# A change to a kernel

A Trainium2 kernel in raw Bass. Each change is traced through the code before it is run; then its result is given, and at the end why.

## The inputs

From the reference program:

~~~python
kernel_name = 'mk_seq_preln_d1_jaxref_r8_926a77'
_drawn_inputs = setup_inputs
def setup_inputs(seed: int=0):
    np.random.seed(seed)
    _w = jnp.asarray
    def _L0_attn_setup():
        import jax, jax.numpy as jnp
        import numpy as np
        HIDDEN = 256
        HEADS = 32
        HEAD_DIM = HIDDEN // HEADS
        MAX_POS = 64
        TABLE = 2 * MAX_POS - 1
        def _rel_bias(rel_pos, seq_len):
            pos = jnp.arange(seq_len)
            rel = pos[None, :] - pos[:, None] + (MAX_POS - 1)
            rel = jnp.clip(rel, 0, TABLE - 1)
            return rel_pos[rel].mean(axis=-1)
        key = jax.random.key(seed)
        k = jax.random.split(key, 6)
        B, S = (16, 64)
        return {'hidden_states': jax.random.normal(k[0], (B, S, HIDDEN), dtype=jnp.float32), 'wq': jax.random.normal(k[1], (HIDDEN, HIDDEN), dtype=jnp.float32) * 0.02, 'wk': jax.random.normal(k[2], (HIDDEN, HIDDEN), dtype=jnp.float32) * 0.02, 'wv': jax.random.normal(k[3], (HIDDEN, HIDDEN), dtype=jnp.float32) * 0.02, 'wo': jax.random.normal(k[4], (HIDDEN, HIDDEN), dtype=jnp.float32) * 0.02, 'rel_pos': jax.random.normal(k[5], (TABLE, HEAD_DIM), dtype=jnp.float32)}
    _L0_attn_in = _L0_attn_setup()
    def _L0_ffn_setup():
        import jax, jax.numpy as jnp
        import numpy as np
        GROUP_SIZE = 64
        def ternary_quant(w_fp32, g=GROUP_SIZE):
            w = w_fp32.astype(jnp.bfloat16)
            w_g = w.reshape(-1, g)
            scale = jnp.clip(jnp.mean(jnp.abs(w_g), axis=-1, keepdims=True), 1e-08, None)
            q = jnp.clip(jnp.round(w_g / scale), -1, 1)
            w_hat = (q * scale).reshape(w.shape)
            return w + jax.lax.stop_gradient(w_hat - w)
        def rms_norm(x):
            eps = jnp.finfo(x.dtype).eps.astype(jnp.float32)
            xf = x.astype(jnp.float32)
            inv = jax.lax.rsqrt(jnp.mean(xf * xf, axis=-1, keepdims=True) + eps)
            return (xf * inv).astype(x.dtype)
        key = jax.random.key(seed)
        k1, k2, k3 = jax.random.split(key, 3)
        B, S, D = (2, 256, 256)
        H = 4 * D
        x = jax.random.normal(k1, (B, S, D), dtype=jnp.float32).astype(jnp.bfloat16)
        w_gate_up = jax.random.normal(k2, (2 * H, D), dtype=jnp.float32) * 0.02
        w_proj = jax.random.normal(k3, (D, H), dtype=jnp.float32) * 0.02
        return {'x': x, 'w_gate_up': w_gate_up, 'w_proj': w_proj}
    _L0_ffn_in = _L0_ffn_setup()
    _d = {'L0_attn_hidden_states': _L0_attn_in['hidden_states'], 'L0_attn_wq': _L0_attn_in['wq'], 'L0_attn_wk': _L0_attn_in['wk'], 'L0_attn_wv': _L0_attn_in['wv'], 'L0_attn_wo': _L0_attn_in['wo'], 'L0_attn_rel_pos': _L0_attn_in['rel_pos'], 'L0_ffn_w_gate_up': _L0_ffn_in['w_gate_up'], 'L0_ffn_w_proj': _L0_ffn_in['w_proj']}
    _x0 = _d['L0_attn_hidden_states']
    _d['L0_attn_hidden_states'] = jax.random.normal(jax.random.fold_in(jax.random.key(seed), 1), (8, 512, 256), dtype=_x0.dtype)
    del _x0
    return _d
def setup_inputs(seed=0):
    import zlib
    import numpy as np
    out = dict(_drawn_inputs(seed))
    spreads = {}
    factors = {'L0_attn_wq': 8.0,
     'L0_attn_wk': 8.0,
     'L0_attn_wv': 8.0,
     'L0_attn_wo': 8.0,
     'L0_attn_rel_pos': 8.0}
    for name, (base, spread) in spreads.items():
        noise = np.random.default_rng([zlib.crc32(name.encode()), seed]).standard_normal(out[name].shape)
        drawn = base * np.exp(spread * noise) if base else spread * noise
        out[name] = jnp.asarray(drawn.astype(out[name].dtype))
    for name, factor in factors.items():
        out[name] = (out[name] * factor).astype(out[name].dtype)
    return out
~~~

## The kernel

This version passes the check below. Parts that the changes do not touch are left out, as marked.

~~~python
import concourse.bass as bass
from concourse import mybir
from contextlib import ExitStack
F32 = mybir.dt.float32
BF16 = mybir.dt.bfloat16
F16 = mybir.dt.float16
ALU = mybir.AluOpType
ACT = mybir.ActivationFunctionType
AX = mybir.AxisListType
P = 128
B, S, D = 8, 512, 256
H, HD = 32, 8
T = S // P
C = D // P
GH = 4
GB = H // GH
NG = B * GB
# ... lines 18 to 24 left out
PARTS = 3
# ... lines 26 to 31 left out
FT = 2 * FF // P
# ... lines 33 to 36 left out
NT = B * T
FIRST_BANKS = (0, 1, 4, 5)
R0 = S - MAX_POS
N_GU = FT // 4
# ... lines 41 to 48 left out
def least(q, step, u, n):
    return q * step + u >= n if isinstance(q, int) else True
def below(q, step, u, n, count):
    return q * step + u + n < count if isinstance(q, int) else True
# ... lines 53 to 68 left out
def build(nc, x, wq_t, wk_t, wv_t, wo_t, rel, rel_rev, w_gu, w_p, eye, anti, hot_c, far_hi, far_lo, key_rows, out):
    with ExitStack() as ctx:
# ... lines 71 to 77 left out
        d["ctx_scr"] = scratch("ctx_scr", [B * H, HD, S], F32)
        d["inv_scr"] = scratch("inv_scr", [B * H, S], F32)
        for name in ("wq", "wk", "wv", "wo"):
            d[name] = sb(name, [P, C, D])
# ... lines 82 to 88 left out
        d["w_hat_p"] = sb("w_hat_p", [P, C, FF], BF16)
        d["w_guT"] = sb("w_guT", [P, C, 2 * FF], BF16)
        d["w_pT"] = sb("w_pT", [P, FF // P, D], BF16)
        d["ps"] = ctx.enter_context(nc.psum_tensor("ps", [P, 8, S], F32))
# ... lines 93 to 135 left out
def build_projections(nc, d, x, wq_t, wk_t, wv_t, wo_t, rel, rel_rev, w_gu, w_p, eye, anti, hot_c,
                      far_hi, far_lo, key_rows):
    ps, v_all = d["ps"], d["v_all"]
    WB = 3 * D
    NQ = WB // QG
    with ExitStack() as ctx:
# ... lines 142 to 147 left out
        xnT = sb("xnT", [P, 2, C, S])
# ... lines 149 to 201 left out
        v_done = sem("v_done")
# ... lines 203 to 208 left out
        flip_done = sem("flip_done")
        flip_copied = sem("flip_copied")
# ... lines 211 to 217 left out
        def transposes(pe, q, u):
# ... lines 219 to 222 left out
            for c in range(C):
# ... lines 224 to 226 left out
        with nc.Block() as block:
            @block.sync
            def _(sp):
# ... lines 230 to 276 left out
                def body(q, u):
                    b = 2 * q + u
                    if below(q, 2, u, 2, B):
                        load(q + 1, u)
                    if isinstance(q, int) and b >= B - 2:
                        for a in range(4):
                            sp.wait_ge(parts_out[a], 16 * PARTS)
                        load_operands(sp, d, b - (B - 2), b - (B - 2))
# ... lines 285 to 291 left out
                    if below(q, 2, u, 2, B):
                        load_raw(q + 1, u)
                    if isinstance(q, int) and b == 0:
                        shifted_rows()
                    if isinstance(q, int) and b == 1:
                        static_rows()
                span(sp, B, 2, body)
            @block.gpsimd
            def _(pool):
# ... lines 301 to 323 left out
                def body(q, u):
                    reset()
                    if below(q, 2, u, 1, B):
                        roots(q + u, 1 - u)
                    ternary(q, u)
                span(pool, B, 2, body)
            @block.vector
            def _(dve):
# ... lines 332 to 376 left out
                def split_qk(q, u, a, step):
# ... lines 378 to 383 left out
                    elif step == 1:
                        landed("rest")
                        mark(nc.vector.tensor_copy(split[:, a, 1, :], rest[:, v, :]), "second part")
                    else:
                        landed("second part")
# ... lines 389 to 412 left out
                norm(0, 0)
                bias_means()
                def body(q, u):
                    if not (isinstance(q, int) and q == 0 and u == 0):
                        reset()
                    more = below(q, 2, u, 1, B)
                    if more:
                        moments(q + u, 1 - u)
                    if least(q, 2, u, 1):
                        dve.wait_ge(parts_ready, 4 * (2 * q + u))
                    if more:
                        step_of_signs = lambda step: signs(q, u, step)
                    else:
                        step_of_signs = lambda step: None
                        for step in range(5):
                            signs(q, u, step)
                    split_qk(q, u, 0, 0)
                    step_of_signs(0)
                    split_qk(q, u, 0, 1)
                    step_of_signs(1)
                    split_qk(q, u, 0, 2)
                    if more:
                        norm(q + u, 1 - u)
                    split_qk(q, u, 1, 0)
                    step_of_signs(2)
                    split_qk(q, u, 1, 1)
                    step_of_signs(3)
                    split_qk(q, u, 1, 2)
                    dve.wait_ge(parts_ready, 4 * (2 * q + u) + 1)
                    split_qk(q, u, 2, 0)
                    step_of_signs(4)
                    split_qk(q, u, 2, 1)
                    dve.wait_ge(parts_ready, 4 * (2 * q + u) + 2)
                    split_qk(q, u, 3, 0)
                    split_qk(q, u, 2, 2)
                    split_qk(q, u, 3, 1)
                    split_qk(q, u, 3, 2)
                    if isinstance(q, int) and 2 * q + u == 1:
                        far_bias()
                span(dve, B, 2, body)
                dve.wait_ge(v_copied, T * B)
                nc.vector.memset(ps[:, 6, :], 0.0)
            @block.scalar
            def _(act):
                def copy_T(q, u):
                    b = 2 * q + u
                    for c in range(C):
                        act.wait_ge(xT_done, 2 * b + c + 1)
                        nc.scalar.copy(xnT[:, u, c, :], ps[:, c, :]).then_inc(xT_copied, 1)
                def raw(q, u):
                    b = 2 * q + u
                    act.wait_ge(raw_in[u], 32 * q + 32)
                    if least(q, 2, u, 1):
                        act.wait_ge(sign_ready, b)
                    if least(q, 2, u, 2):
                        act.wait_ge(hat_ready, b - 1)
                    nc.scalar.copy(w_bf[:, u], w_raw[:, u, :]).then_inc(raw_parts, 1)
                    nc.scalar.activation(w_abs[:], w_raw[:, u, :], ACT.Abs).then_inc(raw_parts, 1)
                    nc.scalar.activation(w_sgn[:], w_raw[:, u, :], ACT.Sign).then_inc(raw_parts, 1)
                def bias_rows(step):
                    left, middle, right = slice(0, R0), slice(R0, R0 + TABLE), slice(R0 + TABLE, EXT)
                    if step == 0:
                        act.wait_ge(beta_ready, 1)
                        nc.scalar.copy(ext[:, left], beta[:, 0, 0:1].broadcast_to([1, R0]))
                        nc.scalar.copy(ext[:, middle], beta[:, 0, :])
                        nc.scalar.copy(ext[:, right], beta[:, 0, TABLE - 1:TABLE].broadcast_to([1, EXT - R0 - TABLE]))
                    elif step == 1:
                        nc.scalar.copy(ext_parts[:, :, left], beta_parts[:, :, 0:1].broadcast_to([1, PARTS, R0]))
                    elif step == 2:
                        nc.scalar.copy(ext_parts[:, :, middle], beta_parts[:])
                        nc.scalar.copy(ext_parts[:, :, right],
                                       beta_parts[:, :, TABLE - 1:TABLE].broadcast_to([1, PARTS, EXT - R0 - TABLE]))
                    else:
                        nc.scalar.copy(ends[:, 0, :], beta_parts[:, :, 0])
                        nc.scalar.copy(ends[:, 1, :], beta_parts[:, :, TABLE - 1]).then_inc(ext_ready, 1)
                def turned_table():
                    for n in range(4):
                        act.wait_ge(flip_done, n // 2 + 1)
                        nc.scalar.copy(toepf[:, HALF * n:HALF * n + HALF],
                                       ps[:, 6 + n % 2, D:D + HALF]).then_inc(flip_copied, 1)
# ... lines 493 to 499 stand in the diff
                        nc.scalar.copy(d["bias_q"][row:row + 32, qt, lo:hi], toepf[row:row + 32, base + lo:base + hi])
                copy_T(0, 0)
                raw(0, 0)
                def body(q, u):
                    b = 2 * q + u
                    for a in range(4):
                        act.wait_ge(qk_done, 4 * b + a + 1)
                        if least(q, 2, u, 1):
                            act.wait_ge(parts_out[a], 16 * PARTS * b)
                        nc.scalar.activation(split[:, a, 0, :], ps[:, 2 + a, :], ACT.Copy,
# ... lines 510 to 524 stand in the diff
                span(act, B, 2, body)
            @block.tensor
            def _(pe):
                pe.wait_ge(id_in, 16)
                transposes(pe, 0, 0)
                pe.wait_ge(wts_in, 64)
                def body(q, u):
                    b = 2 * q + u
                    pe.wait_ge(xT_copied, 2 * b + 2)
                    for a in range(4):
                        w = d[("wq", "wk")[a // 2]]
                        if least(q, 2, u, 1):
                            pe.wait_ge(parts_ready, 4 * b + a - 3)
                        for c in range(C):
                            last = nc.tensor.matmul(ps[:, 2 + a, :], w[:, c, P * (a % 2):P * (a % 2) + P],
                                                    xnT[:, u, c, :], start=(c == 0), stop=(c == C - 1))
                        last.then_inc(qk_done, 1)
                    if below(q, 2, u, 1, B):
                        transposes(pe, q + u, 1 - u)
                    for t in range(T):
                        if least(q, 2, u, 1) or t >= 2:
                            pe.wait_ge(v_copied, 4 * b + t - 1)
                        for c in range(C):
# ... lines 548 to 554 stand in the diff
                        for n in range(4):
                            if n == 2:
                                pe.wait_ge(flip_copied, 2)
                            last = nc.tensor.matmul(ps[:, 6 + n % 2, D:D + HALF], anti32[:],
                                                    toep[:, HALF * n:HALF * n + HALF], start=True, stop=True)
                            if n % 2:
                                last.then_inc(flip_done, 1)
                span(pe, B, 2, body)
def ahead(q, u, n):
    return q + (u + n) // NBUF, (u + n) % NBUF
def feed_forward(nc, d, x, out, ctx):
    ps, w_guT, w_pT = d["ps"], d["w_guT"], d["w_pT"]
    NF = FF // P
    def sb(name, shape, dt=F32):
        return ctx.enter_context(nc.sbuf_tensor(name, shape, dt))
    def sem(name):
        return ctx.enter_context(nc.semaphore(name))
    cT = sb("cT", [P, 4, C, P])
    inv_sums = sb("inv_sums", [P, 4, C, P])
    xr = sb("xr", [P, 4, D])
    y = sb("y", [P, 4, D])
    ys = sb("ys", [P, D])
    x_hl = sb("x_hl", [P, 2, 2, D], F16)
    x_T = sb("x_T", [P, 2, 4, P], F16)
    sil = sb("sil", [P, FF])
    hh = sb("hh", [P, 2, FF])
    squares = sb("squares", [P, FF])
    sq_sum = sb("sq_sum", [P, 2])
    h_hi = sb("h_hi", [P, 2, FF], F16)
    h_lo = sb("h_lo", [P, 2, FF], F16)
    h_T = sb("h_T", [P, 2, NF, P], F16)
    o_sb = sb("o_sb", [P, 2, D])
    stats = sb("stats2", [P, 6])
    mean_var = sb("mean_var2", [P, 2, 2])
    consts = sb("consts2", [P, 4])
    var_eps = sb("var_eps2", [P, 1])
    root = sb("root", [P, 1])
    rstd = sb("rstd2", [P, 2])
    ms_eps = sb("ms_eps", [P, 1])
    inv = sb("inv", [P, 2])
    in_done = [sem(f"tile_in{u}") for u in range(4)]
    own = sem("ffn_own")
    pool_own = sem("ffn_pool_own")
    var_ready = sem("var_ready2")
    rstd_ready = sem("rstd_ready2")
    c_ready = sem("c_ready")
    wo_done = sem("wo_done")
    y_ready = sem("y_ready")
    xs_ready = sem("xs_ready")
    xt_done = sem("xt_done")
    xt_copied = sem("xt_copied")
    gate_done = sem("gate_done")
    up_done = sem("up_done")
    silu_done = sem("silu_done")
    h_ready = sem("h_ready")
    sq_done = sem("sq_done")
    inv_ready = sem("inv_ready")
    hi_ready = sem("hi_ready")
    lo_ready = sem("lo_ready")
    ht_done = sem("ht_done")
    ht_copied = sem("ht_copied")
    down_done = sem("down_done")
    o_ready = sem("o_ready")
    o_out = [sem("o_out0"), sem("o_out1")]
    wo_ps = ps[:, 0, 0:D]
    down_ps = ps[:, 1, D:2 * D]
    x_ps = ps[:, 1, 0:D].bitcast(F16).rearrange("p (j i) -> p j i", i=P)
    h_ps = [ps[:, 6 + a, :].bitcast(F16).rearrange("p (j i) -> p j i", i=P) for a in range(2)]
    def sync(sp):
        def load(q, u):
            if least(q, 4, u, 4):
                sp.wait_ge(y_ready, 4 * q + u - 3)
            for c in range(C):
                heads = d["ctx_scr"][bass.ds(H * q + (H // C) * c, H // C)]
                sp.dma_start(cT[:, u, c, :], heads[:, :, P * u:P * u + P]).then_inc(in_done[u], 16)
                inv = d["inv_scr"][bass.ds(H * q + (H // C) * c, H // C), P * u:P * u + P]
                sp.dma_start(inv_sums[:, u, c, :], inv.unsqueeze(1).broadcast_to([H // C, HD, P])
                             ).then_inc(in_done[u], 16)
            sp.dma_start(xr[:, u, :], x[q, P * u:P * u + P, :]).then_inc(in_done[u], 16)
        def store(q, u):
# ... lines 635 to 638 left out
        def others(all_stored):
            def body(q, u):
                if below(q, 4, u, 4, NT):
                    if not isinstance(q, int):
# ... lines 643 to 678 left out
    def vector(dve):
# ... lines 680 to 734 left out
        def others(last_inverses):
            def body(q, u):
                reset()
                hidden(q, u)
                if isinstance(q, int) and 4 * q + u == 0:
# ... lines 740 to 791 left out
    def tensor(pe):
        def project(q, u):
# ... lines 794 to 797 left out
            for c in range(C):
                last = nc.tensor.matmul(wo_ps, cT[:, u, c, :], d["wo"][:, c, :],
                                        start=(c == 0), stop=(c == C - 1))
            last.then_inc(wo_done, 1)
        def transpose_x(q, u):
# ... lines 803 to 808 left out
            for a in range(2):
                for c in range(C):
# ... lines 811 to 825 left out
        def transpose_h(q, u):
            t = 4 * q + u
            for a, (part, ready) in enumerate(((h_hi, hi_ready), (h_lo, lo_ready))):
# ... lines 829 to 831 left out
                for j in range(NF):
                    last = nc.tensor.transpose(h_ps[a][:, j, :], part[:, u % 2, P * j:P * j + P], d["id_16"][:])
# ... lines 834 to 851 left out
        def others(banks_free):
            def body(q, u):
# ... lines 854 to 856 left out
                if isinstance(q, int) and 4 * q + u == 1:
# ... lines 858 to 869 left out
def attention(nc, d, ctx, next_stage):
    ps, v_all, bias_q, hot, near_t = d["ps"], d["v_all"], d["bias_q"], d["hot"], d["near_t"]
# ... lines 872 to 912 left out
    def sync(sp):
# ... lines 914 to 946 left out
        def body(q, u):
            if isinstance(q, int) and NBUF * q + u == 0:
                load_operands(sp, d, NBUF - 1, NBUF - 1)
                for a in range(4):
                    sp.wait_ge(d["parts_out"][a], 16 * PARTS * B)
# ... lines 952 to 959 left out
            if isinstance(q, int) and q > 0:
# ... lines 961 to 990 left out
    def vector(dve):
        link, reset, _, _ = make_link(dve, own)
        def split_max(q, u, step):
            g = NBUF * q + u
            n = GH * T
            part = [max_parts[:, u % 2, n * a:n * a + n] for a in range(PARTS)]
            if step == 0:
# ... lines 998 to 1003 left out
                nc.vector.tensor_scalar(part[0], row_max[:, u % 2, :], -1.0, None, ALU.mult).then_inc(own, 1)
            elif step == 1:
                dve.wait_ge(own, 1)
                nc.vector.scalar_tensor_tensor(out=max_rest[:], in0=row_max[:, u % 2, :], scalar=-1.0,
                                               in1=part[0], op0=ALU.mult, op1=ALU.subtract).then_inc(own, 1)
            elif step == 2:
                dve.wait_ge(own, 2)
                nc.vector.tensor_copy(part[1], max_rest[:]).then_inc(own, 1)
            else:
                dve.wait_ge(own, 3)
                nc.vector.tensor_tensor(part[2], max_rest[:], part[1], ALU.subtract).then_inc(maxp_ready, 1)
        def invert(q, u):
            dve.wait_ge(sums_in[u % 2], 16 * GH * (2 * q + u // 2 + 1))
            if least(q, NBUF, u, 2):
                dve.wait_ge(inv_out[u % 2], 16 * (2 * q + u // 2))
            nc.vector.reciprocal(inv_sb[:, u % 2, :], sums_sb[:, u % 2, :]).then_inc(inv_ready, 1)
        def near_bias(q, u, kt):
            lo, hi = window(kt)
            dve.wait_ge(raw_done, T * (NBUF * q + u) + kt + 1)
            near = ps[:, 2 + BY_DVE, lo:hi]
            nc.vector.tensor_tensor(near, near, bias_k[:, kt, 0:hi - lo], ALU.add).then_inc(near_added, 1)
        def maxima(q, u, first=False):
            v = u % 2
            if least(q, NBUF, u, 1):
                dve.sem_clear(s_done[1 - v])
            for i in range(GH * T):
                dve.wait_ge(s_done[v], i + 1)
                bank = FIRST_BANKS[i % 4] if first else i % 2
                last = nc.vector.tensor_tensor_reduce(out=ps[:, bank, :], in0=ps[:, bank, :],
                                                      in1=bias_q[:, i % T, :], scale=1.0, scalar=-3.0e38,
                                                      op0=ALU.add, op1=ALU.max,
                                                      accum_out=row_max[:, v, i:i + 1])
                last.then_inc(s_maxed, 1)
                if i % T == 0 and not first:
                    near_bias(*ahead(q, u, -2), i // T)
                if i in (1, 2, 3, 4) and least(q, NBUF, u, 1):
                    split_max(*ahead(q, u, -1), i - 1)
                if i == 8 and least(q, NBUF, u, 4):
                    invert(*ahead(q, u, -4))
        maxima(0, 0, first=True)
        maxima(0, 1, first=True)
        dve.wait_ge(bias_copied, 1)
        def body(q, u):
            if below(q, NBUF, u, 2, NG):
                maxima(*ahead(q, u, 2))
            else:
                if NBUF * q + u == NG - 2:
                    for step in range(4):
                        split_max(NG // NBUF - 1, NBUF - 1, step)
                if NBUF * q + u == NG - 1:
                    invert(q, 0)
                    invert(q, 1)
                    first_norms(0)
                for kt in range(T):
                    near_bias(q, u, kt)
                    if NBUF * q + u == NG - 1 and kt >= 1:
                        first_norms(kt)
        first_norms, feed_forward_others = ff_vector(dve)
        span(dve, NG, NBUF, body)
        invert(NG // NBUF - 1, 2)
        feed_forward_others(lambda: invert(NG // NBUF - 1, 3))
    def scalar(act):
        def copy_max(q, u):
            g = NBUF * q + u
            act.wait_ge(maxT_done, g + 1)
            if least(q, NBUF, u, 2):
                act.wait_ge(max_in[u % 2], 16 * PARTS * (2 * q + u // 2))
            nc.scalar.copy(max_rows[:, u % 2, :], ps[0:PARTS * GH * T, 7, 0:P]).then_inc(maxr_ready, 1)
        def copy_ctx(q, u):
            g = NBUF * q + u
            act.wait_ge(pv_done, T * (g + 1))
            if least(q, NBUF, u, 2):
                act.wait_ge(ctx_out[u % 2], 16 * GH * (2 * q + u // 2))
                act.wait_ge(sums_in[u % 2], 16 * GH * (2 * q + u // 2))
            nc.scalar.copy(ctx_sb[:, u % 2, :], ps[:, 6, :]).then_inc(ctx_ready, 1)
        act.wait_ge(ones_ready, 1)
        for kt in range(T):
            act.wait_ge(bias_done, kt // 2 + 1)
            for j in range(4):
                lo, hi, _ = strip(4 * kt + j)
                off = lo - window(kt)[0]
                last = nc.scalar.copy(bias_k[32 * j:32 * j + 32, kt, off:off + hi - lo],
                                      ps[32 * j:32 * j + 32, 2 + kt // 2,
                                         2 * P * (kt % 2) + off:2 * P * (kt % 2) + off + hi - lo])
        last.then_inc(bias_copied, 1)
        for n in range(N_GU + C):
            act.wait_ge(hat_T, n + 1)
            bank = ps[:, 2 + n % 2, :].bitcast(BF16)
            if n < N_GU:
                dst = d["w_guT"][:, :, 4 * P * n:4 * P * n + 4 * P].rearrange("p c (a i) -> p c a i", a=4)
                for c in range(C):
                    last = nc.scalar.copy(dst[:, c], bank.rearrange("p (a c i) -> p c a i", c=C, i=P)[:, c])
                last.then_inc(hat_copied, 1)
# ... lines 1097 to 1104 stand in the diff
                for pair in range(2):
                    act.wait_ge(st_done, 8 * g + 2 * kt + pair + 1)
                    if pair == 1:
                        act.wait_ge(near_added, T * g + kt + 1)
                    if pair == 0 and (least(q, NBUF, u, 1) or kt >= 2):
                        act.wait_ge(pv_done, T * g + kt - 1)
                    bank = 2 + 2 * pair
                    nc.scalar.activation(probs[:, kt % 2, 2 * pair:2 * pair + 2, :],
                                         ps[:, bank:bank + 2, :], ACT.Exp).then_inc(exp_done, 1)
                if kt == 0 and least(q, NBUF, u, 1):
                    copy_ctx(*ahead(q, u, -1))
                if kt == 1 and below(q, NBUF, u, 1, NG):
                    copy_max(*ahead(q, u, 1))
        span(act, NG, NBUF, body)
        first_copy, feed_forward_others = ff_scalar(act)
        first_copy()
        copy_ctx(NG // NBUF - 1, NBUF - 1)
        feed_forward_others()
    def tensor(pe):
        def weights_T(n, part):
            if part == 0:
                if n >= 2:
# ... lines 1127 to 1140 stand in the diff
            h, qt = i // T, i % T
            if i == 0:
                pe.wait_ge(ops_in[u], 96 * q + 96)
            n = 4 if first else 2
            if least(q, NBUF, u, 1) or i >= n:
                pe.wait_ge(s_maxed, GH * T * g + i - n + 1)
            nc.tensor.matmul(ps[:, FIRST_BANKS[i % 4] if first else i % 2, :], q_op[0:S_ROWS, u, h, P * qt:P * qt + P],
                             k_op[0:S_ROWS, u, h, :], start=True, stop=True).then_inc(s_done[u % 2], 1)
        def max_T(q, u):
            g = NBUF * q + u
            pe.wait_ge(maxp_ready, g + 1)
            if least(q, NBUF, u, 1):
                pe.wait_ge(maxr_ready, g)
            nc.tensor.matmul(ps[0:PARTS * GH * T, 7, 0:P], max_parts[:, u % 2, :], d["id_bf"][:],
                             start=True, stop=True).then_inc(maxT_done, 1)
        def shifted(q, u, kt, pair, between):
            g = NBUF * q + u
            if kt == 0 and pair == 0:
                pe.wait_ge(max_in[u % 2], 16 * PARTS * (2 * q + u // 2 + 1))
            if least(q, NBUF, u, 1) or kt >= 1:
                pe.wait_ge(exp_done, 8 * g + 2 * kt + pair - 1)
            for h in (2 * pair + 1, 2 * pair):
                last = nc.tensor.matmul(ps[:, 2 + h, :], k_op[0:ALL_ROWS, u, h, P * kt:P * kt + P],
                                        q_op[0:ALL_ROWS, u, h, :], start=True, stop=(h == BY_DVE),
                                        skip_group_check=True)
                if h == BY_DVE:
                    last.then_inc(raw_done, 1)
            if kt == T - 1 and pair == 1:
                last.then_inc(qk_used, 1)
            between()
            for h in (2 * pair, 2 * pair + 1):
                if h == BY_DVE:
                    continue
                for j in range(4):
                    lo, hi, off = strip(4 * kt + j)
                    last = nc.tensor.matmul(ps[32 * j:32 * j + 32, 2 + h, lo:hi], hot[:],
                                            near_t[:, off:off + hi - lo], start=False, stop=True,
                                            skip_group_check=True)
            last.then_inc(st_done, 1)
        def values(q, u, kt):
            g = NBUF * q + u
            pe.wait_ge(exp_done, 8 * g + 2 * kt + 2)
            if kt == 0:
                pe.wait_ge(v_ready, g + 1)
                if least(q, NBUF, u, 1):
                    pe.wait_ge(ctx_ready, g)
            for h in range(GH):
                last = nc.tensor.matmul(ps[32 * h:32 * h + VW, 6, :], v_st[:, u % 2, kt, h, :],
                                        probs[:, kt % 2, h, :], start=(kt == 0), stop=(kt == T - 1),
                                        skip_group_check=True)
            last.then_inc(pv_done, 1)
        pe.wait_ge(d["rows_in"], 32)
        for kt in range(T):
            for j in range(4):
                lo, hi, off = strip(4 * kt + j)
                col = 2 * P * (kt % 2) + lo - window(kt)[0]
                last = nc.tensor.matmul(ps[32 * j:32 * j + 32, 2 + kt // 2, col:col + hi - lo], hot[:],
                                        near_t[:, off:off + hi - lo], start=True, stop=True,
                                        skip_group_check=True)
            if kt % 2:
                last.then_inc(bias_done, 1)
# ... lines 1202 to 1209 stand in the diff
        pe.wait_ge(s_maxed, 2 * GH * T)
        def body(q, u):
            more = below(q, NBUF, u, 2, NG)
            for kt in range(T):
                def score(i):
                    if more:
                        scores(*ahead(q, u, 2), 4 * kt + i)
                for pair in range(2):
                    shifted(q, u, kt, pair, lambda: score(pair))
                score(2)
                if kt >= 1:
                    values(q, u, kt - 1)
                elif least(q, NBUF, u, 1):
                    values(*ahead(q, u, -1), T - 1)
                score(3)
                if kt == 1 and below(q, NBUF, u, 1, NG):
                    max_T(*ahead(q, u, 1))
                if kt >= 1 and isinstance(q, int) and NBUF * q + u == NG - 1:
                    if kt == 1:
                        pe.wait_ge(s_maxed, GH * T * NG)
                    first_products(kt - 1)
        first_products, feed_forward_others = ff_tensor(pe)
        span(pe, NG, NBUF, body)
        values(NG // NBUF - 1, NBUF - 1, T - 1)
        def banks_free():
            pe.wait_ge(ctx_ready, NG)
            pe.wait_ge(maxr_ready, NG)
        feed_forward_others(banks_free)
    return sync, gpsimd, vector, scalar, tensor
def kernel(**inputs):
    import numpy as np
    import concourse.bacc as bacc
    from concourse.bass_utils import run_bass_kernel_spmd
    a = {k: np.ascontiguousarray(v) for k, v in inputs.items()}
    arrays = {}
    def regroup(w):
        return np.ascontiguousarray(w.T.reshape(D, GB, GH, HD).transpose(0, 1, 3, 2).reshape(D, D))
    rel = a["L0_attn_rel_pos"]
    blk = np.arange(KB)
    row_kb = np.tile(blk, PARTS)
    q_blk = np.arange(S) // 32
    f32 = np.float32
    arrays["x"] = a["L0_attn_hidden_states"]
    arrays["wq_t"] = regroup(a["L0_attn_wq"])
    arrays["wk_t"] = regroup(a["L0_attn_wk"])
    arrays["wv_t"] = np.ascontiguousarray(a["L0_attn_wv"].T)
    arrays["wo_t"] = np.ascontiguousarray(a["L0_attn_wo"].T)
    arrays["rel"] = rel.reshape(1, TABLE * HD)
    arrays["rel_rev"] = np.ascontiguousarray(rel[::-1]).reshape(1, TABLE * HD)
    arrays["w_gu"] = a["L0_ffn_w_gate_up"]
    arrays["w_p"] = a["L0_ffn_w_proj"]
    arrays["eye"] = np.eye(P, dtype=f32)
    arrays["anti"] = np.ascontiguousarray(np.eye(P, dtype=f32)[::-1])
    arrays["hot_c"] = np.tile(np.eye(32, dtype=f32)[::-1], (PARTS, 1))
    arrays["far_hi"] = (q_blk[None, :] <= row_kb[:, None] - 3).astype(f32)
    arrays["far_lo"] = (q_blk[None, :] >= row_kb[:, None] + 3).astype(f32)
    arrays["key_rows"] = np.concatenate([(q_blk[None, :] == row_kb[:, None]).astype(f32),
                                         np.ones((PARTS, S), f32)])
    nc = bacc.Bacc("TRN2", target_bir_lowering=False, num_devices=1)
    aps = [nc.dram_tensor(f"in_{n}", v.shape, F32, kind="ExternalInput").ap() for n, v in arrays.items()]
    out = nc.dram_tensor("out_0", (B, S, D), F32, kind="ExternalOutput").ap()
    build(nc, *aps, out)
    r = run_bass_kernel_spmd(nc, [{f"in_{n}": v for n, v in arrays.items()}], core_ids=[0])
    return r.results[0]["out_0"]
~~~

## The check

Each version is built for the chip and then run in the instruction-level simulator with its race detector on. The run must end, and the outputs must be finite and agree with the reference within bounds. A version can fail by a data race, a semaphore race, a deadlock, NaN or inf, wrong values, a read of memory that it has not written, or a refusal by the build. The simulator fills memory that was never written with NaN and refuses most reads of bytes that still belong to an earlier tile.

## Change 1, to the kernel above

~~~diff
--- before.py
+++ after.py
@@ -493,7 +493,7 @@
                 def near_bias(first):
                     act.wait_ge(flip_copied, 4)
                     act.wait_ge(bias_zero, 1)
-                    for qb in (first, first + 1):
+                    for qb in range(first, first + 4):
                         lo, hi = max(0, qb - 2) * 32, min(KB, qb + 3) * 32
                         qt, row = qb // 4, 32 * (qb % 4)
                         base = S - P - P * qt
@@ -510,15 +510,15 @@
                                              scale=(HD ** -0.5, 1.0)[a // 2]).then_inc(head_part, 1)
                         if isinstance(q, int) and b == 0:
                             bias_rows(a)
-                        if isinstance(q, int) and b >= B - 2:
-                            near_bias(8 * (b - (B - 2)) + 2 * a)
+                        if isinstance(q, int) and b == B - 1:
+                            near_bias(4 * a)
                     if below(q, 2, u, 1, B):
                         copy_T(q + u, 1 - u)
                     for t in range(T):
                         act.wait_ge(v_done, 4 * b + t + 1)
                         nc.scalar.copy(v_all[:, bass.ds(GB * b, GB), t, :],
                                        ps[:, 6 + t % 2, 0:D].rearrange("p (g c) -> p g c", g=GB)).then_inc(v_copied, 1)
-                    if isinstance(q, int) and b == 1:
+                    if isinstance(q, int) and b == B - 2:
                         turned_table()
                     if below(q, 2, u, 1, B):
                         raw(q + u, 1 - u)
@@ -548,7 +548,7 @@
                             last = nc.tensor.matmul(ps[:, 6 + t % 2, 0:D], xnT[:, u, c, P * t:P * t + P],
                                                     d["wv"][:, c, :], start=(c == 0), stop=(c == C - 1))
                         last.then_inc(v_done, 1)
-                    if isinstance(q, int) and b == 1:
+                    if isinstance(q, int) and b == B - 2:
                         pe.wait_ge(toep_in, n_toep)
                         pe.wait_ge(rel_in, 16 * 7)
                         pe.wait_ge(v_copied, 4 * b + 4)
@@ -1097,8 +1097,7 @@
             else:
                 nc.scalar.copy(d["w_pT"][:, :, P * (n - N_GU):P * (n - N_GU) + P],
                                bank.rearrange("p (j i) -> p j i", i=P)).then_inc(hat_copied, 1)
-            if n == 4:
-                copy_max(0, 0)
+        copy_max(0, 0)
         def body(q, u):
             g = NBUF * q + u
             for kt in range(T):
@@ -1127,14 +1126,14 @@
                     pe.wait_ge(hat_copied, n - 1)
                 else:
                     pe.wait_ge(bias_copied, 1)
-            for j in (2 * part, 2 * part + 1):
+            for j in range(4 * part, 4 * part + 4):
                 if n < N_GU:
                     src = d["w_hat_gu"][:, 4 * n + j // C, P * (j % C):P * (j % C) + P]
                 else:
                     src = d["w_hat_p"][:, n - N_GU, P * j:P * j + P]
                 last = nc.tensor.transpose(ps[:, 2 + n % 2, :].bitcast(BF16)[:, P * j:P * j + P], src,
                                            d["id_bf"][:])
-            if part == 3:
+            if part == 1:
                 last.then_inc(hat_T, 1)
         def scores(q, u, i, first=False):
             g = NBUF * q + u
@@ -1202,8 +1201,9 @@
         for g in range(2):
             for i in range(GH * T):
                 scores(0, g, i, first=True)
-                if i % 5 < 4 and i < 15:
-                    weights_T(3 * g + i // 5, i % 5)
+                k = 2 * (GH * T * g + i - 6) / 3
+                if k >= 0 and round(k) < 2 * (N_GU + C) and (GH * T * g + i) % 3 != 2:
+                    weights_T(round(k) // 2, round(k) % 2)
                 if g == 1 and i == 9:
                     max_T(0, 0)
         pe.wait_ge(hat_copied, N_GU + C)
~~~

### Trace

1. The diff, hunk by hunk.
 - ACT `near_bias`: `range(first, first + 4)` replaces two query blocks. It touches `toepf`, `bias_q`, `flip_copied`, `bias_zero`.
 - ACT body: `near_bias(4 * a)` at b = B-1 only. `turned_table()` moves from b = 1 to b = B-2 = 6. It reads `ps[:, 6 + n % 2, D:D + HALF]`.
 - PE body: the flip products move from b = 1 to b = 6, on banks 6 and 7.
 - ACT attention prologue: `copy_max(0, 0)` runs after the `n` loop. It touches bank 7 and `maxT_done`.
 - PE `weights_T`: four transposes per part and two parts, on banks 2 and 3, with `hat_T`.
 - PE prologue: new placement by `k`.

2. Is every query block still written? Before, b = 6 gave first = 0, 2, 4, 6 and b = 7 gave 8, 10, 12, 14, two blocks each, so 0..15. Now b = 7 gives 0, 4, 8, 12 with four each, again 0..15. The values qt = 0..3 and row = 0, 32, 64, 96 are unchanged.

3. Are the new conditions reachable as Python integers? `isinstance(q, int) and b >= B - 2` already drove both last batches, so b = 6 and b = 7 are unrolled.

4. Does `near_bias` get its table? `act.wait_ge(flip_copied, 4)` at b = 7 comes after `turned_table` at b = 6 on the same queue, whose four copies each `.then_inc(flip_copied, 1)`. The wait covers the read-after-write, and no other engine has to act in between.

5. Can the moved flips deadlock? At b = 6 PE waits for `v_copied` 4*6+4 = 28. ACT makes copies 25..28 before `turned_table`. PE then issues n = 0, 1 and raises `flip_done` to 1. ACT copies both, giving `flip_copied` 2. PE issues n = 2, 3, giving `flip_done` 2, and ACT finishes. The `toep_in` and `rel_in` waits belong to loads started at b = 0 or before. It does not deadlock.

6. What happens to the banks after the flips? ACT reads n = 2 from bank 6 and n = 3 from bank 7, columns from D on. PE continues into b = 7, whose value products write `ps[:, 6 + t % 2, 0:D]`, the same banks, all partitions. What orders the t = 0 product of b = 7 behind ACT's n = 2 copy?
 - `xT_copied` 2*7+2 = 16: `copy_T(q + u, 1 - u)` in body 6 precedes the value copies, so it is earlier than `turned_table`.
 - `parts_ready` 4*7+a-3 = 25..28: these match DVE's parts of batch 6, which rest on ACT's `head_part` of batch 6, also earlier.
 - `v_copied` 4*7+0-1 = 27 for t = 0 and 28 for t = 1: both are met by copies before `turned_table`. Only t = 2, at 29, and t = 3, at 30, need an ACT copy of batch 7.
 - No printed PE wait on `flip_copied` goes past 2.

7. Was the old place equally open? At b = 1 the next batch is 2, with `v_copied` waits of 7 and 8, also already met. But PE body 2 runs `transposes(pe, q + u, 1 - u)` for batch 3 before its value products. Its input is made by DVE's `norm(q + u, 1 - u)` in body 2, which stands after `split_qk(q, u, 0, 0..2)`. Those split the heads that ACT's activation of batch 2 produced, with `.then_inc(head_part, 1)`, and that activation follows `turned_table` on ACT's queue. The waits inside `transposes` and step 0 of `split_qk` are left out, but these are the data they must wait for. So the old place had an indirect order through DVE.

8. Does that path exist at b = 7? `if below(q, 2, u, 1, B)` gives 7 + 1 < 8, false, so no transposes run. The path disappears, and the value products t = 0 and t = 1 of the last batch have nothing that places them after the flip copies n = 2 and n = 3.

9. Do disjoint columns save it? The columns are 0:D against D:D+HALF, so the bytes do not meet. The Trainium skill's PSUM page says a TensorE write and a ScalarE read of one bank and quadrant at once collide even at different addresses, and that guarding must be by bank and quadrant. The code itself keeps this rule: `pe.wait_ge(v_copied, 4 * b + 4)` guards flips whose columns differ from the values. In practice eight large fp32 products stand between the flips and the first value product, so a real overlap in time is unlikely. A detector that goes by ordering would report it; one that goes by overlap would not.

10. `weights_T` placement. FF = 1024 gives FT = 16, N_GU = 4, and six groups of two parts. With m = 16g + i, m = 6, 7, 9, 10, 12, 13, 15, 16, 18, 19, 21, 22 give round(k) = 0..11 in turn (2/3 rounds to 1, 8/3 to 3, and so on). At m = 24, round(k) = 12 stops it. All twelve parts run once, in order.

11. Part contents: j = 0..3 and 4..7, eight blocks of 128 bf16 in a 1024-column bank, with `hat_T` raised at part 1. The n = 2 part 0 at m = 12 waits for `hat_copied` 1, and ACT can supply it after m = 7. The n = 0 and 1 parts wait for `bias_copied`, and the first scores use banks 0, 1, 4, 5, clear of 2 and 3.

12. `copy_max(0, 0)` after n = 5: `hat_T` 6 arrives at m = 22 and `max_T(0, 0)` follows at m = 25. It waits for `maxp_ready` 1, raised by DVE at i = 4 of batch 1, which is m = 20. PE has issued that score. PE then needs `hat_copied` 6, raised before `copy_max`. There is no cycle.

13. Forecast: coverage, table order and the prologue schedule hold. The one open place is banks 6 and 7 between `turned_table` at b = 6 and the value products t = 0, 1 at b = 7, where the order through `transposes` is gone. A bank conflict reported as a data race is the likeliest failure. The remaining doubt is whether unordered accesses to disjoint columns of a bank are reported without overlap in time.

Verdict before the run: it fails with a data race (chance of passing: 40 in 100).

### Result

The version failed with a data race.

~~~text
PsumBankConflict: PSUM bank conflict (core 0): Activation READ(ps) and the earlier PE WRITE(ps) both use PSUM bank 6, partitions 0-31, and nothing orders them: the earlier instruction is PE instruction #190 and engine Activation is only synchronized with PE instructions through #180.
Prior Instruction I-1488 :  PE Matmult out=[dt.float32@ps_set+3072:[[4096, 128], [1, 256]]] in=[dt.float32@wv_set+256:[[512, 128], [1, 256]], dt.float32@xnT_set+1536:[[2048, 128], [1, 128]]] start_tensor_calc=False stop_tensor_calc=True tile_size=(128, 128) tile_position=(0, 0)  update:S[v_done]++1
Current Instruction I-1177 : ACT TensorCopy wait:S[flip_done]>=2 out=[dt.float32@toepf_set+448:[[896, 128], [1, 224]]] in=[dt.float32@ps_set+3328:[[4096, 128], [1, 224]]]  update:S[flip_copied]++1
~~~

## Trying a fix

Steps 6 and 8 found it: PE #190 (`xnT_set+1536`, `ps_set+3072`) is batch 7's t = 0 product, and I-1177 is copy n = 2 (`toepf_set+448`). Bank 7 has the same gap. PE must wait for `flip_copied` 4 before these value products.

~~~diff
--- before.py
+++ after.py
@@ -542,4 +542,6 @@
                     if below(q, 2, u, 1, B):
                         transposes(pe, q + u, 1 - u)
+                    if isinstance(q, int) and b == B - 1:
+                        pe.wait_ge(flip_copied, 4)
                     for t in range(T):
                         if least(q, 2, u, 1) or t >= 2:
~~~

The wait puts both flip copies, on banks 6 and 7, ahead of every value product of batch 7. ACT needs only `flip_done` 2 for them, which PE raised in batch 6, so no cycle arises. The count is exactly four increments. The remaining risk is a second fault in the rearranged attention prologue, hidden so far because the run stopped earlier; its printed waits appear consistent. Chance of passing: 88 in 100.

The patched version passed the check.

The pass confirms that the wait orders ACT's copies before the value products of batch 7, for banks 6 and 7 alike, and the rearranged prologue ran with it; the patched version was not run on a chip. It cures the fault and keeps every hunk. For t = 0 a count of 3 would do; waiting for 4 gives up an overlap of that product with copy n = 3 in bank 7.

## Why change 1 failed

The deciding rule, from the Trainium skill's PSUM page and the message: two engines on one bank and quadrant need ordering, though columns differ. At b = 1 the order was indirect, likely through `transposes` and DVE's `norm`, behind `split_qk` of heads that ACT copies after `turned_table`. On a chip an overlap raises an error and corrupts reads; whether these two overlap there was not run.

The trace in hindsight. Steps 6 and 8 decided it and hold. Step 9's doubt, whether unordered accesses to disjoint columns of a bank are reported, is settled: they are. Step 7 rested on left-out waits in `transposes` and `split_qk`, and step 5 guessed where the `toep_in` and `rel_in` loads start. Bank 7 against t = 1 was never reported by itself; the code shows the same gap there.

To carry over. When a block that shares PSUM banks with another engine moves to another place, find what orders its last access to each bank and quadrant before the other engine's next access there, even at other columns, and check whether that order depends on work that is skipped at the new place.
